# Rotary causal cross-attention without softmax, then a routed expert feed-forward layer

A Trainium2 kernel in raw Bass, and a series of changes to it. Each change is traced through the code, then its result is given.

The kernel normalises 2048 tokens in 16 tiles, runs rotary causal attention over eight units of two tiles, applies a per-head normalisation, a gate and a residual, and then sends each token through one expert. Each engine runs its own program, and hand-placed semaphores are the only ordering between them. In the attention loop PE transposes, projects and forms scores, the vector engine rotates, masks and sums heads, the scalar engine evacuates banks and splits `q` by head and `k` by group, and Pool adds the rotated halves of `k`. Buffers such as `k_groups` and `q_heads` have two slots chosen by unit parity. The counts in `ring_counts` are preset by Pool to `START`, which is 5, so that waits for an earlier unit's release pass in the first units.

## The inputs

The reference program's inputs, by name, type and shape:

~~~text
x: float32 [32, 64, 128]
ctx_1024: float32 [32, 64, 128]
L0_xattn_W_Q: float32 [16, 128, 8]
L0_xattn_W_K: float32 [16, 128, 8]
L0_xattn_W_V: float32 [16, 128, 8]
L0_xattn_g_w: float32 [128, 128]
L0_xattn_g_b: float32 [128]
L0_xattn_out_w: float32 [128, 128]
L0_xattn_out_b: float32 [128]
L0_ffn_Wg: float32 [128, 8]
L0_ffn_bg: float32 [8]
L0_ffn_W1: float32 [8, 128, 512]
L0_ffn_b1: float32 [8, 512]
L0_ffn_W2: float32 [8, 512, 128]
L0_ffn_b2: float32 [8, 128]
~~~

## The kernel

This version passes the check below. Parts that the changes do not touch are left out, as marked.

~~~python
from contextlib import ExitStack
import numpy as np
import concourse.bass as bass
from concourse import mybir
F32 = mybir.dt.float32
BF16 = mybir.dt.bfloat16
I32 = mybir.dt.int32
ALU = mybir.AluOpType
ACT = mybir.ActivationFunctionType
AX = mybir.AxisListType
P = 128
BATCH, SEQ, D = 32, 64, 128
HEADS, HD = 16, 8
TOKENS = BATCH * SEQ
TILES = TOKENS // P
UNIT = 2 * P
UNITS = TOKENS // UNIT
UB = UNIT // SEQ
GROUPS = 4
GH = HEADS // GROUPS
Q = 32
QUARTER = TOKENS // 4
QT = TILES // 4
EXPERTS, HIDDEN = 8, 512
HC = HIDDEN // P
SLOT_TILES = TILES + EXPERTS - 1
ROW = 2 * D + 1
EPS = 1e-5
RING = 12
NO_TOKEN = 1 << 16
CONST_PARTS = [("ident", P), ("rotary", 4 * SEQ), ("causal", SEQ), ("head_in_group", GH),
# ... lines 32 to 35 left out
for _name, _width in CONST_PARTS:
    CONST_AT[_name] = (_at, _width)
    _at += _width
CONST_WIDTH = _at
EARLY_CONSTS = CONST_AT["head_mean"][0]
ATTN_WEIGHTS = ["q", "q_pair_swapped", "k", "k_pair_swapped", "v_transposed", "gate", "out"]
def build(nc, x, ctx, w_attn, g_b, out_b, w_gate, b_gate, w1, b1, w2, b2, consts, out):
    stack = ExitStack()
    with stack:
        def sb(name, shape, dt=F32):
            return stack.enter_context(nc.sbuf_tensor(name, shape, dt))
        def bank(name):
            return stack.enter_context(nc.psum_tensor(name, [P, 512], F32))
        def sem(name):
            return stack.enter_context(nc.semaphore(name))
        token_rows = nc.dram_tensor("token_rows", [TOKENS, ROW], F32, kind="Internal").ap()
        cst = sb("cst", [P, CONST_WIDTH])
        wat = sb("wat", [P, len(ATTN_WEIGHTS), P])
        w_v = sb("w_v", [P, P])
        warm = sb("warm", [P, 512], BF16)
        gate_bias = sb("gate_bias", [P, 1])
        out_bias = sb("out_bias", [P, D])
        router_bias = sb("router_bias", [P, EXPERTS])
        router_w = sb("router_w", [P, Q])
        w1_all = sb("w1_all", [P, EXPERTS * HIDDEN])
        w2_all = sb("w2_all", [P, EXPERTS * HC * D])
        b1_all = sb("b1_all", [P, EXPERTS * HC])
        b2_all = sb("b2_all", [P, EXPERTS * D])
        x_all = sb("x_all", [P, TILES, D])
        x_plus_b = sb("x_plus_b", [P, TILES, D])
        stats = sb("stats", [P, TILES, 6])
        mean_var = sb("mean_var", [P, TILES, 2])
        std = sb("std", [P, TILES])
        rstd = sb("rstd", [P, TILES])
        xn = [sb(f"xn{r}", [P, 2, D]) for r in range(2)]
        ctx_in = [sb(f"ctx_in{r}", [P, 2, D]) for r in range(2)]
        xcT = [sb(f"xcT{r}", [P, 2 * UNIT]) for r in range(2)]
        q_parts = sb("q_parts", [P, 2, UNIT])
        k_parts = sb("k_parts", [P, 2, UNIT])
        q_sum = [sb(f"q_sum{r}", [P, UNIT]) for r in range(2)]
        k_sum = [sb(f"k_sum{r}", [P, UNIT]) for r in range(2)]
        q_heads = [sb(f"q_heads{r}", [P, UB, GH, SEQ]) for r in range(2)]
        k_groups = [sb(f"k_groups{r}", [P, GROUPS, UNIT]) for r in range(2)]
        v_batches = [sb(f"v_batches{r}", [P, 2, 2, P]) for r in range(2)]
        sim = [sb(f"sim{j}", [P, 2, 512]) for j in range(2)]
# ... lines 81 to 140 left out
        def const(name, *dims):
            at, width = CONST_AT[name]
            part = cst[:, at:at + width]
            if dims:
                part = part.rearrange("p (a b) -> p a b", a=dims[0])
            return part
        consts_in, late_consts_in, attn_w_in, bias_in, expert_w_in = map(
            sem, ("consts_in", "late_consts_in", "attn_w_in", "bias_in", "expert_w_in"))
        x_in = [sem(f"x_in{c}") for c in range(4)]
        ctx_ld = [sem(f"ctx_ld{r}") for r in range(2)]
        zeroed, warm_zeroed = map(sem, ("zeroed", "warm_zeroed"))
        xb_done = sem("xb_done")
        dve_step = sem("dve_step")
# ... lines 154 to 156 left out
        q_done, k_done, gv_done = map(sem, ("q_done", "k_done", "gv_done"))
        q_rotated, k_rotated, q_summed, k_summed = map(sem, ("q_rotated", "k_rotated", "q_summed", "k_summed"))
        qh_done, kg_done, gv_copied = map(sem, ("qh_done", "kg_done", "gv_copied"))
        scores_done, sim_done, av_done = map(sem, ("scores_done", "sim_done", "av_done"))
        head0_done, head_added, ret_done = map(sem, ("head0_done", "head_added", "ret_done"))
# ... lines 162 to 176 left out
        START = 4 + 1
        ring_counts = [xT_done, gv_done, scores_done, av_done, ret_done, sim_done, kg_done, qh_done,
                       slotT_copied, hidden_done, silu_done, y_done, y_biased]
        block = stack.enter_context(nc.Block())
        @block.sync
        def _(sp):
            x_tiles = x.rearrange("(t p) d -> p t d", p=P)
            ctx_units = ctx.rearrange("(m j p) d -> m p j d", p=P, j=2)
            def load_ctx(m, r):
                sp.wait_ge(xT_done, START + m - 1)
                sp.dma_start(ctx_in[r][:, :, :],
                             ctx_units[m] if isinstance(m, int)
                             else ctx_units[bass.ds(m, 1)].rearrange("m p j d -> (m p) j d")
                             ).then_inc(ctx_ld[r], 16)
            for c in range(4):
                sp.dma_start(x_all[:, QT * c:QT * c + QT, :], x_tiles[:, QT * c:QT * c + QT, :]).then_inc(x_in[c], 16)
                if c == 0:
                    load_ctx(0, 0)
                    sp.dma_start(wat[:, :, :], w_attn).then_inc(attn_w_in, 16)
            load_ctx(1, 1)
            sp.dma_start(cst[:, EARLY_CONSTS:CONST_WIDTH], consts[:, EARLY_CONSTS:CONST_WIDTH]).then_inc(late_consts_in, 16)
            for m in range(2, UNITS):
                load_ctx(m, m % 2)
            sp.dma_start(w1_all[:, :], w1).then_inc(expert_w_in, 16)
            sp.dma_start(w2_all[:, :], w2).then_inc(expert_w_in, 16)
            sp.dma_start(b1_all[:, :], b1).then_inc(expert_w_in, 16)
            sp.dma_start(b2_all[:, :], b2.partition_broadcast(P)).then_inc(expert_w_in, 16)
            row_tiles = token_rows.rearrange("(t p) r -> p t r", p=P)
            for c in range(4):
                sp.wait_ge(xn2_done, c + 1)
                sp.dma_start(row_tiles[:, QT * c:QT * c + QT, 0:2 * D], rows[:, QT * c:QT * c + QT, :]
                             ).then_inc(rows_out, 16)
            sp.wait_ge(weight_done, 1)
            with nc.allow_non_contiguous_dma(reason="one weight per token"):
                sp.dma_start(row_tiles[:, :, 2 * D:ROW], top_weight[:, :].unsqueeze(2)).then_inc(weights_out, 16)
        @block.gpsimd
        def _(pool):
            for count in ring_counts:
                pool.sem_inc(count, START)
            for r in range(2):
                pool.memset(k_groups[r][:, :, :], 0.0).then_inc(zeroed, 1)
                pool.memset(v_batches[r][:, :, :, :], 0.0).then_inc(zeroed, 1)
            def add_k(m, r):
                pool.wait_ge(k_rotated, m + 1)
                pool.wait_ge(kg_done, START + m - 1)
                pool.tensor_tensor(k_sum[r][:, :], k_parts[:, 0, :], k_parts[:, 1, :], ALU.add).then_inc(k_summed, 1)
            add_k(0, 0)
            pool.wait_ge(bias_in, 64)
            for c in range(4):
                pool.wait_ge(x_in[c], 16)
                tiles = slice(QT * c, QT * c + QT)
                pool.tensor_tensor(x_plus_b[:, tiles, :], x_all[:, tiles, :],
                                   out_bias[:, :].unsqueeze(1).broadcast_to([P, QT, D]), ALU.add).then_inc(xb_done, 1)
                if c == 0:
                    add_k(1, 1)
            with pool.Fori(0, (UNITS - 2) // 2) as n:
                for r in range(2):
                    add_k(2 * n + 2 + r, r)
            for c in range(4):
                cols = slice(QUARTER * c, QUARTER * c + QUARTER)
                pool.wait_ge(ret_done, START + QT * (c + 1))
                pool.wait_ge(gv_copied, 2 * (c + 1))
                pool.tensor_tensor(ret_gate[:, cols], retT[:, cols], gateT[:, cols], ALU.mult).then_inc(ret_gated, 1)
            last_row = pool.to_reg(TOKENS - 1)
            pool.wait_ge(indices_done, 1)
            pool.wait_ge(rows_out, 64)
            pool.wait_ge(weights_out, 16)
            def gather(i):
                u = i % RING
                if i >= RING:
                    pool.wait_ge(scattered[u], 16 * (i // RING))
                pool.indirect_dma_start(out=got_rows[u][:, :], out_offset=None, in_=token_rows[:, :],
                                        in_offset=bass.IndirectOffsetOnAxis(ap=indices[:, 0, i:i + 1], axis=0),
                                        bounds_check=last_row, oob_is_err=False).then_inc(got[u], 16)
            def scatter(i):
                pool.wait_ge(out_done, i + 1)
                pool.indirect_dma_start(out=out[:, :],
                                        out_offset=bass.IndirectOffsetOnAxis(ap=indices[:, 1, i:i + 1], axis=0),
                                        in_=got_rows[i % RING][:, 0:D], in_offset=None,
                                        bounds_check=last_row, oob_is_err=False).then_inc(scattered[i % RING], 16)
            AHEAD = RING - 2
            for i in range(AHEAD):
                gather(i)
            for i in range(SLOT_TILES):
                if i + AHEAD < SLOT_TILES:
                    gather(i + AHEAD)
                scatter(i)
            for u in range(RING):
                pool.wait_ge(scattered[u], 16 * len(range(u, SLOT_TILES, RING)))
        @block.scalar
        def _(act):
            act.dma_start(cst[:, 0:EARLY_CONSTS], consts[:, 0:EARLY_CONSTS]).then_inc(consts_in, 16)
            act.dma_start(gate_bias[:, :], g_b).then_inc(bias_in, 16)
            act.dma_start(out_bias[:, :], out_b.partition_broadcast(P)).then_inc(bias_in, 16)
            act.dma_start(router_bias[:, :], b_gate.partition_broadcast(P)).then_inc(bias_in, 16)
            act.dma_start(router_w[:, :], w_gate).then_inc(bias_in, 16)
            def roots(tiles, step):
                act.wait_ge(var_done, step)
                nc.scalar.activation(std[:, tiles], rstd[:, tiles], ACT.Sqrt).then_inc(std_done, 1)
            roots(slice(0, QT), 1)
            act.wait_ge(wv_done, 1)
            nc.scalar.activation(w_v[:, :], bank_gv[:, 0:P], ACT.Copy).then_inc(wv_copied, 1)
            act.wait_ge(bias_in, 64)
            act.wait_ge(consts_in, 16)
            act.wait_ge(zeroed, 4)
            head_mask = const("head_in_group")
            def copy_transposed(m, r):
                act.wait_ge(xT_done, START + m + 1)
                act.wait_ge(gv_done, START + m - 1)
                nc.scalar.activation(xcT[r][:, :], bank_t[:, :], ACT.Copy).then_inc(xcT_done, 1)
            def split_q(m, r):
                act.wait_ge(q_summed, m + 1)
                act.wait_ge(scores_done, START + 4 * (m - 1))
                for h in range(GH):
                    last = nc.scalar.activation(q_heads[r][:, :, h, :], q_sum[r][:, :].rearrange("p (b i) -> p b i", b=UB),
                                                ACT.Copy, scale=head_mask[:, h:h + 1])
                last.then_inc(qh_done, 1)
            def split_k(m, r):
                act.wait_ge(k_summed, m + 1)
                act.wait_ge(scores_done, START + 4 * (m - 1))
                for g in range(GROUPS):
                    last = nc.scalar.activation(k_groups[r][Q * g:Q * g + Q, g, :], k_sum[r][Q * g:Q * g + Q, :], ACT.Copy)
                last.then_inc(kg_done, 1)
            def gate_and_values(m, r):
                act.wait_ge(gv_done, START + m + 1)
                act.wait_ge(av_done, START + 2 * (m - 1))
                nc.scalar.activation(gateT[:, bass.ds(m * UNIT, UNIT)], bank_gv[:, 0:UNIT], ACT.Silu,
                                     bias=gate_bias[:, 0:1])
                values = bank_gv[:, UNIT:2 * UNIT].rearrange("p (j f) -> p j f", j=2)
                nc.scalar.activation(v_batches[r][0:64, :, 0, :], values[0:64], ACT.Copy)
                nc.scalar.activation(v_batches[r][64:128, :, 1, :], values[64:128], ACT.Copy).then_inc(gv_copied, 1)
            def first_head(m, j):
                tile = 2 * m + j
                act.wait_ge(av_done, START + tile + 1)
                act.wait_ge(ret_done, START + tile)
                nc.scalar.activation(ret_sum[j][:, 0, :].rearrange("p (b i) -> p b i", b=2),
                                     bank_o[j][:, :].rearrange("p (b h i) -> p b h i", b=2, h=GH)[:, :, 0, :],
                                     ACT.Copy, scale=head_mask[:, 0:1]).then_inc(head0_done, 1)
            def unit(m, r, more=True):
                if more:
                    copy_transposed(m + 1, 1 - r)
                first_head(m, 0)
                if more:
                    split_q(m + 1, 1 - r)
                    split_k(m + 1, 1 - r)
                    gate_and_values(m + 1, 1 - r)
                first_head(m, 1)
            copy_transposed(0, 0)
            roots(slice(QT, TILES), 2)
            nc.scalar.activation(std[:, 0:1], std[:, 0:1], ACT.Silu)
            split_q(0, 0)
            split_k(0, 0)
            gate_and_values(0, 0)
            with act.Fori(0, (UNITS - 2) // 2) as n:
                for r in range(2):
                    unit(2 * n + r, r)
            unit(UNITS - 2, 0)
            unit(UNITS - 1, 1, more=False)
            for c in range(4):
                cols = slice(QUARTER * c, QUARTER * c + QUARTER)
                act.wait_ge(ret_done, START + QT * (c + 1))
                act.wait_ge(xb_done, c + 1)
                nc.scalar.activation(squares[:, cols], retT[:, cols], ACT.Square).then_inc(squared, 1)
            act.wait_ge(hvar_eps, 1)
            nc.scalar.activation(head_std[:, :], head_var[:, :], ACT.Sqrt).then_inc(hstd_done, 1)
            def copy_xn2T(c):
                act.wait_ge(xn2T_done, c + 1)
                nc.scalar.activation(xn2T[:, QUARTER * c:QUARTER * c + QUARTER], bank_s[c % 2][:, :], ACT.Copy
                                     ).then_inc(xn2T_copied, 1)
            for c in range(4):
                act.wait_ge(var2_done, c + 1)
                nc.scalar.activation(std2[:, QT * c:QT * c + QT], var_eps2[:, QT * c:QT * c + QT], ACT.Sqrt
                                     ).then_inc(std2_done, 1)
                if c >= 1:
# ... lines 351 to 356 left out
            def silu(i, r):
                e = act.value_load(tile_expert[0:1, bass.ds(i, 1)], min_val=0, max_val=EXPERTS - 1)
                act.wait_ge(hidden_done, START + i + 1)
                act.wait_ge(y_done, START + i - 1)
                h_bank = (bank_q, bank_k)[r]
                for c in range(HC):
                    last = nc.scalar.activation(hiddenT[r][:, c, :], h_bank[:, P * c:P * c + P], ACT.Silu,
                                                bias=b1_all[:, bass.ds(e * HC + c, 1)])
                last.then_inc(silu_done, 1)
# ... lines 366 to 368 left out
        def _(dve):
            steps = [0]
            def chain(ins):
                steps[0] += 1
                ins.then_inc(dve_step, 1)
                dve.wait_ge(dve_step, steps[0])
            nc.vector.memset(warm[:, :], 0.0).then_inc(warm_zeroed, 1)
            def statistics(first, end):
                for t in range(first, end):
                    if t % QT == 0:
                        dve.wait_ge(x_in[t // QT], 16)
                    last = nc.vector.bn_stats(stats[:, t, :], x_all[:, t, :])
                return last
            def variances(first, end):
                for t in range(first, end):
                    last = nc.vector.bn_aggr(mean_var[:, t, :], stats[:, t, :])
                chain(last)
                nc.vector.tensor_scalar(rstd[:, first:end], mean_var[:, first:end, 1], EPS, None, ALU.add
                                        ).then_inc(var_done, 1)
            def invert_std(first, end, step):
                dve.wait_ge(std_done, step)
                nc.vector.reciprocal(rstd[:, first:end], std[:, first:end]).then_inc(rstd_done, 1)
                dve.wait_ge(rstd_done, step)
            chain(statistics(0, QT))
            variances(0, QT)
            statistics(QT, 2 * QT)
            invert_std(0, QT, 1)
            rotary = const("rotary", 4)
            causal = const("causal").unsqueeze(1).broadcast_to([P, 2 * GH, SEQ])
            head_mask = const("head_in_group")
            def normalise(m, r):
                dve.wait_ge(xT_done, START + m - 1)
                for j in range(2):
                    tile = 2 * m + j
                    last = nc.vector.tensor_scalar(
                        xn[r][:, j, :], x_all[:, bass.ds(tile, 1), :].rearrange("p a d -> p (a d)"),
                        mean_var[:, bass.ds(tile, 1), 0:1].rearrange("p a b -> p (a b)"),
                        rstd[:, bass.ds(tile, 1)], ALU.subtract, ALU.mult)
                last.then_inc(xn_done, 1)
            def rotate(parts, bank, table):
                return nc.vector.tensor_tensor(
                    parts[:, :, :].rearrange("p s (b i) -> p s b i", b=UB),
                    bank[:, :].rearrange("p (s b i) -> p s b i", s=2, b=UB),
                    rotary[:, table:table + 2, :].unsqueeze(2).broadcast_to([P, 2, UB, SEQ]), ALU.mult)
            def rotate_qk(m, r):
                dve.wait_ge(q_done, m + 1)
                dve.wait_ge(q_summed, m)
                rotate(q_parts, bank_q, 0).then_inc(q_rotated, 1)
                dve.wait_ge(k_done, m + 1)
                dve.wait_ge(k_summed, m)
                rotate(k_parts, bank_k, 2).then_inc(k_rotated, 1)
                dve.wait_ge(q_rotated, m + 1)
                dve.wait_ge(qh_done, START + m - 1)
                nc.vector.tensor_tensor(q_sum[r][:, :], q_parts[:, 0, :], q_parts[:, 1, :], ALU.add
                                        ).then_inc(q_summed, 1)
            def mask_scores(m, j):
                tile = 2 * m + j
                for gp in range(2):
                    dve.wait_ge(scores_done, START + 4 * m + 2 * j + gp + 1)
                    if gp == 0:
                        dve.wait_ge(av_done, START + tile)
                    nc.vector.tensor_tensor(sim[j][:, gp, :].rearrange("p (h i) -> p h i", i=SEQ),
                                            bank_s[gp][:, :].rearrange("p (h i) -> p h i", i=SEQ),
                                            causal, ALU.mult).then_inc(sim_done, 1)
            def add_heads(m, j):
                tile = 2 * m + j
                products = bank_o[j][:, :].rearrange("p (b h i) -> p b h i", b=2, h=GH)
                dve.wait_ge(head0_done, tile + 1)
                for h in range(1, GH):
                    if h > 1:
                        dve.wait_ge(head_added, 2 * tile + h - 1)
                    before = ret_sum[j][:, h - 1, :].rearrange("p (b i) -> p b i", b=2)
                    after = ret_sum[j][:, h, :] if h < GH - 1 else retT[:, bass.ds(tile * P, P)]
                    ins = nc.vector.scalar_tensor_tensor(
                        out=after.rearrange("p (b i) -> p b i", b=2), in0=products[:, :, h, :],
                        scalar=head_mask[:, h:h + 1], in1=before, op0=ALU.mult, op1=ALU.add)
                    ins.then_inc(head_added if h < GH - 1 else ret_done, 1)
            def unit(m, r, more=1):
                mask_scores(m, 0)
                if more:
                    rotate_qk(m + 1, 1 - r)
                add_heads(m, 0)
                mask_scores(m, 1)
                if more == 2 or more is True:
                    normalise(m + 2, r)
                add_heads(m, 1)
            normalise(0, 0)
            normalise(1, 1)
            chain(statistics(2 * QT, TILES))
            variances(QT, TILES)
            dve.wait_ge(consts_in, 16)
            rotate_qk(0, 0)
            invert_std(QT, TILES, 2)
            with dve.Fori(0, (UNITS - 2) // 2) as n:
                for r in range(2):
                    unit(2 * n + r, r, more=2)
            unit(UNITS - 2, 0, more=1)
            unit(UNITS - 1, 1, more=0)
            dve.wait_ge(hvar_done, 1)
            nc.vector.tensor_scalar(head_var[:, :], bank_t[:, :], EPS, None, ALU.add).then_inc(hvar_eps, 1)
            dve.wait_ge(hstd_done, 1)
            nc.vector.reciprocal(head_rstd[:, :], head_std[:, :]).then_inc(hrstd_done, 1)
            def close_attention(c):
                dve.wait_ge(spread_done, c + 1)
                dve.wait_ge(ret_gated, c + 1)
                if c >= 2:
                    dve.wait_ge(proj_done, c - 1)
                nc.vector.tensor_tensor(attn[c % 2][:, :], (bank_q, bank_k)[c % 2][:, :],
                                        ret_gate[:, QUARTER * c:QUARTER * c + QUARTER], ALU.mult
                                        ).then_inc(attn_done, 1)
            def residual(c):
                tiles = slice(QT * c, QT * c + QT)
                dve.wait_ge(proj_done, c + 1)
                dve.wait_ge(xb_done, c + 1)
# ... lines 483 to 485 left out
                dve.wait_ge(x1_done, c + 1)
                for t in range(QT * c, QT * c + QT):
                    last = nc.vector.bn_stats(stats2[:, t, :], rows[:, t, D:2 * D])
                chain(last)
                for t in range(QT * c, QT * c + QT):
                    last = nc.vector.bn_aggr(mean_var2[:, t, :], stats2[:, t, :])
                chain(last)
                nc.vector.tensor_scalar(var_eps2[:, tiles], mean_var2[:, tiles, 1], EPS, None, ALU.add
                                        ).then_inc(var2_done, 1)
            def normalise2(c):
                tiles = slice(QT * c, QT * c + QT)
                dve.wait_ge(std2_done, c + 1)
                chain(nc.vector.reciprocal(rstd2[:, tiles], std2[:, tiles]))
                for t in range(QT * c, QT * c + QT):
                    last = nc.vector.tensor_scalar(rows[:, t, 0:D], rows[:, t, D:2 * D], mean_var2[:, t, 0:1],
                                                   rstd2[:, t:t + 1], ALU.subtract, ALU.mult)
                last.then_inc(xn2_done, 1)
# ... lines 503 to 515 left out
            dve.wait_ge(logits_turned, 1)
            turned = bank_t[:, :].rearrange("p (k c e) -> p c k e", k=QT, c=4)[:, :, :, 0:EXPERTS]
            chain(nc.vector.tensor_tensor(
                logits[:, :, :].rearrange("p (c k) e -> p c k e", c=4), turned,
                router_bias[:, :].unsqueeze(1).unsqueeze(1).broadcast_to([P, 4, QT, EXPERTS]), ALU.add))
            chain(nc.vector.tensor_reduce(top[:, :], logits[:, :, :], AX.X, ALU.max))
            top_b = top[:, :].unsqueeze(2).broadcast_to(te)
# ... lines 523 to 582 left out
            def fetch_w1(i, r):
                e = dve.value_load(tile_expert[0:1, bass.ds(i, 1)], min_val=0, max_val=EXPERTS - 1)
                dve.wait_ge(hidden_done, START + i - 1)
                nc.vector.tensor_copy(w1_now[r][:, :], w1_all[:, bass.ds(e * HIDDEN, HIDDEN)]).then_inc(w1_copied, 1)
            def copy_slotT(i, r):
                dve.wait_ge(slotT_done, i + 1)
                dve.wait_ge(hidden_done, START + i - 1)
                nc.vector.tensor_copy(slotT[r][:, :], bank_s[r][:, 0:P]).then_inc(slotT_copied, 1)
            def finish(i, r, u):
                e = dve.value_load(tile_expert[0:1, bass.ds(i, 1)], min_val=0, max_val=EXPERTS - 1)
                dve.wait_ge(y_done, START + i + 1)
                nc.vector.tensor_tensor(y_bias[r][:, :], bank_o[r][:, 0:D], b2_all[:, bass.ds(e * D, D)], ALU.add
                                        ).then_inc(y_biased, 1)
                dve.wait_ge(y_biased, START + i + 1)
                nc.vector.scalar_tensor_tensor(out=got_rows[u][:, 0:D], in0=y_bias[r][:, :],
                                               scalar=got_rows[u][:, 2 * D:ROW], in1=got_rows[u][:, D:2 * D],
                                               op0=ALU.mult, op1=ALU.add).then_inc(out_done, 1)
            for i in range(2):
                fetch_w1(i, i)
                copy_slotT(i, i)
            for i in range(SLOT_TILES):
                if i + 2 < SLOT_TILES:
                    fetch_w1(i + 2, i % 2)
                    copy_slotT(i + 2, i % 2)
                finish(i, i % 2, i % RING)
        @block.tensor
        def _(pe):
            mm = nc.tensor.matmul
            ident = const("ident")
            def keep_warm(n):
                for _ in range(n):
                    mm(bank_s[0][:, :], warm[:, 0:P], warm[:, :], start=True, stop=True)
            pe.wait_ge(warm_zeroed, 1)
            keep_warm(9)
            pe.wait_ge(consts_in, 16)
            pe.wait_ge(attn_w_in, 16)
            mm(bank_gv[:, 0:P], wat[:, 4, :], const("centre"), start=True, stop=True).then_inc(wv_done, 1)
            def turn(m, r, round_):
                pe.wait_ge(xn_done, m + 1)
                pe.wait_ge(ctx_ld[r], 16 * (round_ + 1))
                pe.wait_ge(xcT_done, m)
                for s, src in enumerate((xn[r], ctx_in[r])):
                    for j in range(2):
                        at = s * UNIT + j * P
                        last = nc.tensor.transpose(bank_t[:, at:at + P], src[:, j, :], ident)
                last.then_inc(xT_done, 1)
            def project_qk(m, r):
                pe.wait_ge(xcT_done, m + 1)
                for bank, w, src, free, done in ((bank_q, 0, 0, q_rotated, q_done), (bank_k, 2, UNIT, k_rotated, k_done)):
                    pe.wait_ge(free, m)
                    for s in range(2):
                        last = mm(bank[:, s * UNIT:s * UNIT + UNIT], wat[:, w + s, :], xcT[r][:, src:src + UNIT],
                                  start=True, stop=True)
                    last.then_inc(done, 1)
            def project_gv(m, r):
                pe.wait_ge(gv_copied, m)
                mm(bank_gv[:, 0:UNIT], wat[:, 5, :], xcT[r][:, 0:UNIT], start=True, stop=True)
                for j in range(2):
                    last = mm(bank_gv[:, UNIT + P * j:UNIT + P * j + P],
                              xcT[r][:, UNIT + P * j:UNIT + P * j + P], w_v[:, :], start=True, stop=True)
                last.then_inc(gv_done, 1)
            def scores(m, r, j):
                if j == 0:
                    pe.wait_ge(qh_done, START + m + 1)
                    pe.wait_ge(kg_done, START + m + 1)
                for gp in range(2):
                    pe.wait_ge(sim_done, START + 4 * m + 2 * j + gp - 1)
                    for b in range(2):
                        for gi in range(2):
                            at = j * P + b * SEQ
                            last = mm(bank_s[gp][SEQ * b:SEQ * b + SEQ, 256 * gi:256 * gi + 256],
                                      k_groups[r][:, 2 * gp + gi, at:at + SEQ],
                                      q_heads[r][:, 2 * j + b, :, :].rearrange("p h i -> p (h i)"),
                                      start=True, stop=True)
                    last.then_inc(scores_done, 1)
            def products(m, r, j):
                tile = 2 * m + j
                if j == 0:
                    pe.wait_ge(gv_copied, m + 1)
                pe.wait_ge(sim_done, START + 4 * m + 2 * j + 2)
                pe.wait_ge(ret_done, START + tile)
                for b in range(2):
                    for g in range(GROUPS):
                        last = mm(bank_o[j][Q * g:Q * g + Q, 256 * b:256 * b + 256],
                                  v_batches[r][:, j, b, Q * g:Q * g + Q],
                                  sim[j][:, g // 2, 256 * (g % 2):256 * (g % 2) + 256], start=True, stop=True)
                last.then_inc(av_done, 1)
            def unit(m, r, next_round, more=True):
                if more:
                    turn(m + 1, 1 - r, next_round)
                scores(m, r, 0)
                if more:
                    project_qk(m + 1, 1 - r)
                products(m, r, 0)
                scores(m, r, 1)
                if more:
                    project_gv(m + 1, 1 - r)
                products(m, r, 1)
            turn(0, 0, 0)
            project_qk(0, 0)
            pe.wait_ge(wv_copied, 1)
            project_gv(0, 0)
            with pe.Fori(0, (UNITS - 2) // 2) as n:
                unit(2 * n, 0, n)
                unit(2 * n + 1, 1, n + 1)
            unit(UNITS - 2, 0, UNITS // 2 - 1)
            unit(UNITS - 1, 1, 0, more=False)
            pe.wait_ge(late_consts_in, 16)
            pe.wait_ge(xcT_done, UNITS)
            for c in range(4):
                pe.wait_ge(squared, c + 1)
                last = mm(bank_t[Q * c:Q * c + Q, :], const("head_mean"), squares[:, QUARTER * c:QUARTER * c + QUARTER],
                          start=True, stop=True)
            last.then_inc(hvar_done, 1)
            def spread(c):
                if c >= 2:
                    pe.wait_ge(attn_done, c - 1)
                mm((bank_q, bank_k)[c % 2][:, :], const("spread", 4)[:, c, :], head_rstd[:, :],
                   start=True, stop=True).then_inc(spread_done, 1)
            def project_out(c):
                pe.wait_ge(attn_done, c + 1)
                if c >= 2:
                    pe.wait_ge(x1_done, c - 1)
                for t in range(QT):
                    last = mm(bank_o[c % 2][:, P * t:P * t + P], attn[c % 2][:, P * t:P * t + P], wat[:, 6, :],
                              start=True, stop=True)
                last.then_inc(proj_done, 1)
            def turn_xn2(c):
                pe.wait_ge(xn2_done, c + 1)
                if c >= 2:
                    pe.wait_ge(xn2T_copied, c - 1)
                for t in range(QT):
                    last = nc.tensor.transpose(bank_s[c % 2][:, P * t:P * t + P], rows[:, QT * c + t, 0:D], ident)
                last.then_inc(xn2T_done, 1)
            def route(c):
                pe.wait_ge(xn2T_copied, c + 1)
                return mm(bank_gv[Q * c:Q * c + Q, :], router_w[:, :], xn2T[:, QUARTER * c:QUARTER * c + QUARTER],
                          start=True, stop=True)
            pe.wait_ge(bias_in, 64)
            pe.wait_ge(hrstd_done, 1)
            spread(0)
# ... lines 724 to 737 left out
            pe.wait_ge(logitsT_copied, 1)
            for k in range(QT):
                last = nc.tensor.transpose(bank_t[:, P * k:P * k + P], logitsT[:, P * k:P * k + P], ident)
            last.then_inc(logits_turned, 1)
# ... lines 742 to 752 left out
            def turn_rows(i, r, u, round_):
                pe.wait_ge(got[u], 16 * (round_ + 1))
                pe.wait_ge(slotT_copied, START + i - 1)
                nc.tensor.transpose(bank_s[r][:, 0:P], got_rows[u][:, 0:D], ident).then_inc(slotT_done, 1)
            def first_layer(i, r):
                pe.wait_ge(slotT_copied, START + i + 1)
                pe.wait_ge(w1_copied, i + 1)
                pe.wait_ge(silu_done, START + i - 1)
                for c in range(HC):
                    last = mm((bank_q, bank_k)[r][:, P * c:P * c + P], w1_now[r][:, P * c:P * c + P], slotT[r][:, :],
                              start=True, stop=True)
                last.then_inc(hidden_done, 1)
            def second_layer(i, r):
                e = pe.value_load(tile_expert[0:1, bass.ds(i, 1)], min_val=0, max_val=EXPERTS - 1)
                pe.wait_ge(silu_done, START + i + 1)
                pe.wait_ge(y_biased, START + i - 1)
                for c in range(HC):
                    last = mm(bank_o[r][:, 0:D], hiddenT[r][:, c, :], w2_all[:, bass.ds((e * HC + c) * D, D)],
                              start=(c == 0), stop=(c == HC - 1))
                last.then_inc(y_done, 1)
# ... lines 773 to 781 left out
def constants():
# ... lines 783 to 805 left out
    full = {
# ... lines 807 to 815 left out
        "iota": np.tile(p, (P, 1)),
        "tile_no": np.tile(np.arange(TILES), (P, 1)),
        "expert_rank": np.tile(EXPERTS - np.arange(EXPERTS), (P, 1)),
        "tile_edge": np.tile(P * np.arange(TILES), (P, 1)),
        "not_first_tile": np.tile(np.arange(EXPERTS * TILES) % TILES != 0, (P, 1)),
# ... lines 821 to 827 left out
def kernel(x, ctx_1024, L0_xattn_W_Q, L0_xattn_W_K, L0_xattn_W_V, L0_xattn_g_w, L0_xattn_g_b, L0_xattn_out_w,
# ... lines 829 to 831 left out
    def per_head(w):
        return np.asarray(w).transpose(1, 0, 2).reshape(D, D)
# ... lines 834 to 838 left out
    arrays = {
# ... lines 840 to 842 left out
        "g_b": np.asarray(L0_xattn_g_b).reshape(D, 1),
        "out_b": np.asarray(L0_xattn_out_b),
        "w_gate": router,
        "b_gate": np.asarray(L0_ffn_bg),
        "w1": np.asarray(L0_ffn_W1).transpose(1, 0, 2).reshape(D, EXPERTS * HIDDEN),
        "b1": np.asarray(L0_ffn_b1).reshape(EXPERTS * HC, P).T,
# ... lines 849 to 854 left out
    for name, a in arrays.items():
        ins[f"in_{name}"] = np.ascontiguousarray(a)
        args.append(nc.dram_tensor(f"in_{name}", a.shape, mybir.dt.from_np(a.dtype), kind="ExternalInput").ap())
    out = nc.dram_tensor("out", (TOKENS, D), F32, kind="ExternalOutput").ap()
# ... lines 859 to 862 left out
~~~

## The check

Each version is built for the chip and then run in the instruction-level simulator with its race detector on. The run must end, and the outputs must be finite and agree with the reference within bounds. A version can fail by a data race (a PSUM bank conflict among them), a semaphore race, a deadlock, NaN or inf, wrong values, a read of memory that it has not written, or a refusal by the build. The simulator fills memory that was never written with NaN and refuses most reads of bytes that still belong to an earlier tile.

## Change 1, to the kernel above

~~~diff
--- before.py
+++ after.py
@@ -266,14 +266,16 @@
         @block.scalar
         def _(act):
             act.dma_start(cst[:, 0:EARLY_CONSTS], consts[:, 0:EARLY_CONSTS]).then_inc(consts_in, 16)
+            act.wait_ge(warm_zeroed, 1)
+            nc.scalar.activation(std[:, 0:1], warm[:, 0:1], ACT.Sqrt)
             act.dma_start(gate_bias[:, :], g_b).then_inc(bias_in, 16)
-            act.dma_start(out_bias[:, :], out_b.partition_broadcast(P)).then_inc(bias_in, 16)
-            act.dma_start(router_bias[:, :], b_gate.partition_broadcast(P)).then_inc(bias_in, 16)
-            act.dma_start(router_w[:, :], w_gate).then_inc(bias_in, 16)
             def roots(tiles, step):
                 act.wait_ge(var_done, step)
                 nc.scalar.activation(std[:, tiles], rstd[:, tiles], ACT.Sqrt).then_inc(std_done, 1)
             roots(slice(0, QT), 1)
+            act.dma_start(out_bias[:, :], out_b.partition_broadcast(P)).then_inc(bias_in, 16)
+            act.dma_start(router_bias[:, :], b_gate.partition_broadcast(P)).then_inc(bias_in, 16)
+            act.dma_start(router_w[:, :], w_gate).then_inc(bias_in, 16)
             act.wait_ge(wv_done, 1)
             nc.scalar.activation(w_v[:, :], bank_gv[:, 0:P], ACT.Copy).then_inc(wv_copied, 1)
             act.wait_ge(bias_in, 64)
@@ -323,9 +325,8 @@
                 first_head(m, 1)
             copy_transposed(0, 0)
             roots(slice(QT, TILES), 2)
-            nc.scalar.activation(std[:, 0:1], std[:, 0:1], ACT.Silu)
+            nc.scalar.activation(warm[:, 0:1], warm[:, 0:1], ACT.Silu)
             split_q(0, 0)
-            split_k(0, 0)
             gate_and_values(0, 0)
             with act.Fori(0, (UNITS - 2) // 2) as n:
                 for r in range(2):
@@ -391,7 +392,6 @@
                 dve.wait_ge(rstd_done, step)
             chain(statistics(0, QT))
             variances(0, QT)
-            statistics(QT, 2 * QT)
             invert_std(0, QT, 1)
             rotary = const("rotary", 4)
             causal = const("causal").unsqueeze(1).broadcast_to([P, 2 * GH, SEQ])
@@ -454,11 +454,16 @@
                 add_heads(m, 1)
             normalise(0, 0)
             normalise(1, 1)
-            chain(statistics(2 * QT, TILES))
+            chain(statistics(QT, TILES))
             variances(QT, TILES)
             dve.wait_ge(consts_in, 16)
             rotate_qk(0, 0)
             invert_std(QT, TILES, 2)
+            dve.wait_ge(k_summed, 1)
+            dve.wait_ge(zeroed, 4)
+            for g in range(GROUPS):
+                last = nc.vector.tensor_copy(k_groups[0][Q * g:Q * g + Q, g, :], k_sum[0][Q * g:Q * g + Q, :])
+            last.then_inc(kg_done, 1)
             with dve.Fori(0, (UNITS - 2) // 2) as n:
                 for r in range(2):
                     unit(2 * n + r, r, more=2)
@@ -613,7 +618,7 @@
                 for _ in range(n):
                     mm(bank_s[0][:, :], warm[:, 0:P], warm[:, :], start=True, stop=True)
             pe.wait_ge(warm_zeroed, 1)
-            keep_warm(9)
+            keep_warm(14)
             pe.wait_ge(consts_in, 16)
             pe.wait_ge(attn_w_in, 16)
             mm(bank_gv[:, 0:P], wat[:, 4, :], const("centre"), start=True, stop=True).then_inc(wv_done, 1)
@@ -678,6 +683,7 @@
                 if more:
                     project_gv(m + 1, 1 - r)
                 products(m, r, 1)
+            keep_warm(6)
             turn(0, 0, 0)
             project_qk(0, 0)
             pe.wait_ge(wv_copied, 1)
~~~

The change adds an early Sqrt into `std[:, 0:1]`, turns the Silu onto `warm`, defers three bias loads, merges the later `statistics` calls, moves unit 0's `k_groups` copy to the vector engine and adds `keep_warm` matmuls. Two things are to be checked: whether the two Sqrt writes of `std[:, 0:1]` are ordered, and whether the Silu's write to `warm` is ordered after every `keep_warm` read.

The added `nc.scalar.activation(std[:, 0:1], warm[:, 0:1], ACT.Sqrt)` raises no semaphore. `roots(slice(0, QT), 1)` then writes `std[:, 0:4]`, column 0 included, after `act.wait_ge(var_done, step)` with step 1. The vector engine raises `var_done` after `statistics(0, QT)` and `variances(0, QT)`, which wait for `x_in[0]` and for its own `dve_step`, never for the scalar engine. No wait carries the first Sqrt's completion to the second. Consecutive ACTIVATEs can overlap, so issuing the second does not show that the first has completed, and the two writes of column 0 are unordered.

`keep_warm(14)` and `keep_warm(6)` both stand before `turn(0, 0, 0)` on PE. The Trainium skill, "TensorE: Matmul & The Clock Gate", states that MATMULs, of which a transpose is one, complete in program order. The last transpose raises `xT_done` from 5 to 6, after all 20 `keep_warm` matmuls, and `copy_transposed(0, 0)` waits for 6 before the Silu. That write is ordered.

The version breaks much earlier, where `roots` writes `std` over the unsynchronised first Sqrt: a data race.

Verdict: it fails with a data race.

Result: the version failed with a data race.

~~~text
RaceCondition: Single-core race (core 0)
WRITE(std) without proper synchronization with prior op WRITE(std) which is Activation instruction #2, but this WRITE is only synchronized with Activation instructions through #0.
Prior Instruction I-258 : ACT Activation wait:S[warm_zeroed]>=1 out=[dt.float32@std_set:[[16, 128], [1, 1]]] in=[dt.bfloat16@warm_set:[[512, 128], [1, 1]], 0, 1, 0] func=ActivationFunctionType.Sqrt 
Current Instruction I-261 : ACT Activation wait:S[var_done]>=1 out=[dt.float32@std_set:[[16, 128], [1, 4]]] in=[dt.float32@rstd_set:[[16, 128], [1, 4]], 0, 1, 0] func=ActivationFunctionType.Sqrt  update:S[std_done]++1
~~~

## Change 2, to the kernel above

~~~diff
--- before.py
+++ after.py
@@ -53,6 +53,7 @@
         wat = sb("wat", [P, len(ATTN_WEIGHTS), P])
         w_v = sb("w_v", [P, P])
         warm = sb("warm", [P, 512], BF16)
+        unused = sb("unused", [P, 4])
         gate_bias = sb("gate_bias", [P, 1])
         out_bias = sb("out_bias", [P, D])
         router_bias = sb("router_bias", [P, EXPERTS])
@@ -266,14 +267,16 @@
         @block.scalar
         def _(act):
             act.dma_start(cst[:, 0:EARLY_CONSTS], consts[:, 0:EARLY_CONSTS]).then_inc(consts_in, 16)
+            act.wait_ge(warm_zeroed, 1)
+            nc.scalar.activation(unused[:, 0:1], warm[:, 0:1], ACT.Sqrt)
             act.dma_start(gate_bias[:, :], g_b).then_inc(bias_in, 16)
-            act.dma_start(out_bias[:, :], out_b.partition_broadcast(P)).then_inc(bias_in, 16)
-            act.dma_start(router_bias[:, :], b_gate.partition_broadcast(P)).then_inc(bias_in, 16)
-            act.dma_start(router_w[:, :], w_gate).then_inc(bias_in, 16)
             def roots(tiles, step):
                 act.wait_ge(var_done, step)
                 nc.scalar.activation(std[:, tiles], rstd[:, tiles], ACT.Sqrt).then_inc(std_done, 1)
             roots(slice(0, QT), 1)
+            act.dma_start(out_bias[:, :], out_b.partition_broadcast(P)).then_inc(bias_in, 16)
+            act.dma_start(router_bias[:, :], b_gate.partition_broadcast(P)).then_inc(bias_in, 16)
+            act.dma_start(router_w[:, :], w_gate).then_inc(bias_in, 16)
             act.wait_ge(wv_done, 1)
             nc.scalar.activation(w_v[:, :], bank_gv[:, 0:P], ACT.Copy).then_inc(wv_copied, 1)
             act.wait_ge(bias_in, 64)
@@ -323,9 +326,8 @@
                 first_head(m, 1)
             copy_transposed(0, 0)
             roots(slice(QT, TILES), 2)
-            nc.scalar.activation(std[:, 0:1], std[:, 0:1], ACT.Silu)
+            nc.scalar.activation(unused[:, 1:2], warm[:, 0:1], ACT.Silu)
             split_q(0, 0)
-            split_k(0, 0)
             gate_and_values(0, 0)
             with act.Fori(0, (UNITS - 2) // 2) as n:
                 for r in range(2):
@@ -391,7 +393,6 @@
                 dve.wait_ge(rstd_done, step)
             chain(statistics(0, QT))
             variances(0, QT)
-            statistics(QT, 2 * QT)
             invert_std(0, QT, 1)
             rotary = const("rotary", 4)
             causal = const("causal").unsqueeze(1).broadcast_to([P, 2 * GH, SEQ])
@@ -459,6 +460,11 @@
             dve.wait_ge(consts_in, 16)
             rotate_qk(0, 0)
             invert_std(QT, TILES, 2)
+            dve.wait_ge(k_summed, 1)
+            dve.wait_ge(zeroed, 4)
+            for g in range(GROUPS):
+                last = nc.vector.tensor_copy(k_groups[0][Q * g:Q * g + Q, g, :], k_sum[0][Q * g:Q * g + Q, :])
+            last.then_inc(kg_done, 1)
             with dve.Fori(0, (UNITS - 2) // 2) as n:
                 for r in range(2):
                     unit(2 * n + r, r, more=2)
@@ -613,7 +619,7 @@
                 for _ in range(n):
                     mm(bank_s[0][:, :], warm[:, 0:P], warm[:, :], start=True, stop=True)
             pe.wait_ge(warm_zeroed, 1)
-            keep_warm(9)
+            keep_warm(14)
             pe.wait_ge(consts_in, 16)
             pe.wait_ge(attn_w_in, 16)
             mm(bank_gv[:, 0:P], wat[:, 4, :], const("centre"), start=True, stop=True).then_inc(wv_done, 1)
@@ -678,6 +684,7 @@
                 if more:
                     project_gv(m + 1, 1 - r)
                 products(m, r, 1)
+            keep_warm(6)
             turn(0, 0, 0)
             project_qk(0, 0)
             pe.wait_ge(wv_copied, 1)
~~~

The change gives the table warm-ups an `unused` buffer, defers three bias loads, removes `statistics(QT, 2 * QT)`, moves unit 0's `k_groups` copy to the vector engine and adds `keep_warm` matmuls. Two things are to be checked: whether `kg_done` increments from two engines arrive in unit order, and whether every tile of `stats` that `variances(QT, TILES)` reads has been written.

`kg_done` starts at 5 and the scalar engine's `split_k(0, 0)` is gone, so the vector engine's copy raises it to 6 for unit 0. `split_k(1, 1)` waits for `k_summed` at 2. Pool's `add_k(1, 1)` needs `k_rotated` at 2, which the vector engine raises inside its loop, behind the copy and behind `mask_scores(0, 0)`. That call waits for scores which PE starts only at `kg_done` of 6. The increments therefore arrive in unit order.

`TILES` is 16 and `QT` is 4. `stats` is filled by `chain(statistics(0, QT))`, tiles 0 to 3, and by `chain(statistics(2 * QT, TILES))`, tiles 8 to 15. The removed call covered tiles 4 to 7. `variances(QT, TILES)` follows directly and runs `nc.vector.bn_aggr(mean_var[:, t, :], stats[:, t, :])` for t from 4 to 15.

Its first `bn_aggr` reads `stats` for tile 4, which no `bn_stats` has written by then. The bytes are still uninitialised, so the version reads memory that it has not written, before the vector engine enters its attention loop.

Verdict: it reads memory that it has not written, or goes out of bounds.

Result: the version read memory that it had not written, or went out of bounds.

~~~text
RuntimeError: Attempt to read data for sbuf tensor stats (id: 21) accessed memory that's uninitialized
~~~

## Change 3, to the kernel above

~~~diff
--- before.py
+++ after.py
@@ -53,6 +53,7 @@
         wat = sb("wat", [P, len(ATTN_WEIGHTS), P])
         w_v = sb("w_v", [P, P])
         warm = sb("warm", [P, 512], BF16)
+        unused = sb("unused", [P, 4])
         gate_bias = sb("gate_bias", [P, 1])
         out_bias = sb("out_bias", [P, D])
         router_bias = sb("router_bias", [P, EXPERTS])
@@ -194,6 +195,9 @@
                     load_ctx(0, 0)
                     sp.dma_start(wat[:, :, :], w_attn).then_inc(attn_w_in, 16)
             load_ctx(1, 1)
+            sp.dma_start(out_bias[:, :], out_b.partition_broadcast(P)).then_inc(bias_in, 16)
+            sp.dma_start(router_bias[:, :], b_gate.partition_broadcast(P)).then_inc(bias_in, 16)
+            sp.dma_start(router_w[:, :], w_gate).then_inc(bias_in, 16)
             sp.dma_start(cst[:, EARLY_CONSTS:CONST_WIDTH], consts[:, EARLY_CONSTS:CONST_WIDTH]).then_inc(late_consts_in, 16)
             for m in range(2, UNITS):
                 load_ctx(m, m % 2)
@@ -266,19 +270,15 @@
         @block.scalar
         def _(act):
             act.dma_start(cst[:, 0:EARLY_CONSTS], consts[:, 0:EARLY_CONSTS]).then_inc(consts_in, 16)
+            act.wait_ge(warm_zeroed, 1)
+            nc.scalar.activation(unused[:, 0:1], warm[:, 0:1], ACT.Sqrt)
             act.dma_start(gate_bias[:, :], g_b).then_inc(bias_in, 16)
-            act.dma_start(out_bias[:, :], out_b.partition_broadcast(P)).then_inc(bias_in, 16)
-            act.dma_start(router_bias[:, :], b_gate.partition_broadcast(P)).then_inc(bias_in, 16)
-            act.dma_start(router_w[:, :], w_gate).then_inc(bias_in, 16)
             def roots(tiles, step):
                 act.wait_ge(var_done, step)
                 nc.scalar.activation(std[:, tiles], rstd[:, tiles], ACT.Sqrt).then_inc(std_done, 1)
             roots(slice(0, QT), 1)
             act.wait_ge(wv_done, 1)
             nc.scalar.activation(w_v[:, :], bank_gv[:, 0:P], ACT.Copy).then_inc(wv_copied, 1)
-            act.wait_ge(bias_in, 64)
-            act.wait_ge(consts_in, 16)
-            act.wait_ge(zeroed, 4)
             head_mask = const("head_in_group")
             def copy_transposed(m, r):
                 act.wait_ge(xT_done, START + m + 1)
@@ -391,7 +391,6 @@
                 dve.wait_ge(rstd_done, step)
             chain(statistics(0, QT))
             variances(0, QT)
-            statistics(QT, 2 * QT)
             invert_std(0, QT, 1)
             rotary = const("rotary", 4)
             causal = const("causal").unsqueeze(1).broadcast_to([P, 2 * GH, SEQ])
@@ -454,11 +453,16 @@
                 add_heads(m, 1)
             normalise(0, 0)
             normalise(1, 1)
-            chain(statistics(2 * QT, TILES))
+            chain(statistics(QT, TILES))
             variances(QT, TILES)
             dve.wait_ge(consts_in, 16)
             rotate_qk(0, 0)
             invert_std(QT, TILES, 2)
+            dve.wait_ge(k_summed, 1)
+            dve.wait_ge(zeroed, 4)
+            for g in range(GROUPS):
+                last = nc.vector.tensor_copy(k_groups[0][Q * g:Q * g + Q, g, :], k_sum[0][Q * g:Q * g + Q, :])
+            last.then_inc(kg_done, 1)
             with dve.Fori(0, (UNITS - 2) // 2) as n:
                 for r in range(2):
                     unit(2 * n + r, r, more=2)
@@ -613,7 +617,7 @@
                 for _ in range(n):
                     mm(bank_s[0][:, :], warm[:, 0:P], warm[:, :], start=True, stop=True)
             pe.wait_ge(warm_zeroed, 1)
-            keep_warm(9)
+            keep_warm(11)
             pe.wait_ge(consts_in, 16)
             pe.wait_ge(attn_w_in, 16)
             mm(bank_gv[:, 0:P], wat[:, 4, :], const("centre"), start=True, stop=True).then_inc(wv_done, 1)
@@ -678,6 +682,7 @@
                 if more:
                     project_gv(m + 1, 1 - r)
                 products(m, r, 1)
+            keep_warm(2)
             turn(0, 0, 0)
             project_qk(0, 0)
             pe.wait_ge(wv_copied, 1)
~~~

The change moves three bias loads to the sync queue, removes three scalar-engine waits, merges the later `statistics` calls, adds a vector-engine copy into `k_groups[0]` and adjusts the warm-ups. Two things are to be checked: whether `gate_bias`, `head_in_group` and the zeroed buffers are ready when the scalar engine uses them, and whether `k_groups[0]` and `kg_done` are updated once per unit, in order.

PE waits for `consts_in` before the matmul that raises `wv_done`, and the scalar engine waits for `wv_done`, so `head_in_group` is loaded. Pool raises `k_summed` in `add_k(0, 0)`, behind its four memsets. By the Trainium skill, "GPSIMD Engine Reference", each core starts an instruction after its share of the one before and completion needs all eight, so `split_k`'s wait covers the zeroed buffers. `gate_bias` has no such path: Pool waits for `bias_in` only after `add_k(0, 0)`, and PE after its loop. `gate_and_values(0, 0)` reads it unordered.

`split_k(0, 0)` remains, and the vector engine copies the same blocks into `k_groups[0]` after `k_summed` at 1 and `zeroed` at 4. Its latest count from the scalar engine, `std_done` at 2, precedes `split_k(0, 0)`. `kg_done` also goes from 5 to 7 for unit 0, releasing unit 1's `scores` early.

The same `k_summed` count releases both writers, while the `gate_bias` read stands behind all four `split_k` ACTIVATEs. The two writes of `k_groups[0]` are met first and race.

Verdict: it fails with a data race.

Result: the version failed with a data race.

~~~text
RaceCondition: Single-core race (core 0)
WRITE(k_groups0) without proper synchronization with prior op WRITE(k_groups0) which is Activation instruction #13, but this WRITE is only synchronized with Activation instructions through #7.
Prior Instruction I-281 : ACT Activation wait:S[scores_done]>=1 out=[dt.float32@k_groups0_set:[[1024, 32], [1, 256]]] in=[dt.float32@k_sum0_set:[[256, 32], [1, 256]], 0, 1, 0] func=ActivationFunctionType.Copy 
Current Instruction I-1433 : DVE TensorCopy wait:S[zeroed]>=4 out=[dt.float32@k_groups0_set:[[1024, 32], [1, 256]]] in=[dt.float32@k_sum0_set:[[256, 32], [1, 256]]] 
~~~

## Change 4, to the kernel above

~~~diff
--- before.py
+++ after.py
@@ -53,6 +53,7 @@
         wat = sb("wat", [P, len(ATTN_WEIGHTS), P])
         w_v = sb("w_v", [P, P])
         warm = sb("warm", [P, 512], BF16)
+        unused = sb("unused", [P, 4])
         gate_bias = sb("gate_bias", [P, 1])
         out_bias = sb("out_bias", [P, D])
         router_bias = sb("router_bias", [P, EXPERTS])
@@ -266,14 +267,16 @@
         @block.scalar
         def _(act):
             act.dma_start(cst[:, 0:EARLY_CONSTS], consts[:, 0:EARLY_CONSTS]).then_inc(consts_in, 16)
+            act.wait_ge(warm_zeroed, 1)
+            nc.scalar.activation(unused[:, 0:1], warm[:, 0:1], ACT.Sqrt)
             act.dma_start(gate_bias[:, :], g_b).then_inc(bias_in, 16)
-            act.dma_start(out_bias[:, :], out_b.partition_broadcast(P)).then_inc(bias_in, 16)
-            act.dma_start(router_bias[:, :], b_gate.partition_broadcast(P)).then_inc(bias_in, 16)
-            act.dma_start(router_w[:, :], w_gate).then_inc(bias_in, 16)
             def roots(tiles, step):
                 act.wait_ge(var_done, step)
                 nc.scalar.activation(std[:, tiles], rstd[:, tiles], ACT.Sqrt).then_inc(std_done, 1)
             roots(slice(0, QT), 1)
+            act.dma_start(out_bias[:, :], out_b.partition_broadcast(P)).then_inc(bias_in, 16)
+            act.dma_start(router_bias[:, :], b_gate.partition_broadcast(P)).then_inc(bias_in, 16)
+            act.dma_start(router_w[:, :], w_gate).then_inc(bias_in, 16)
             act.wait_ge(wv_done, 1)
             nc.scalar.activation(w_v[:, :], bank_gv[:, 0:P], ACT.Copy).then_inc(wv_copied, 1)
             act.wait_ge(bias_in, 64)
@@ -323,9 +326,8 @@
                 first_head(m, 1)
             copy_transposed(0, 0)
             roots(slice(QT, TILES), 2)
-            nc.scalar.activation(std[:, 0:1], std[:, 0:1], ACT.Silu)
+            nc.scalar.activation(unused[:, 1:2], warm[:, 0:1], ACT.Silu)
             split_q(0, 0)
-            split_k(0, 0)
             gate_and_values(0, 0)
             with act.Fori(0, (UNITS - 2) // 2) as n:
                 for r in range(2):
@@ -391,7 +393,6 @@
                 dve.wait_ge(rstd_done, step)
             chain(statistics(0, QT))
             variances(0, QT)
-            statistics(QT, 2 * QT)
             invert_std(0, QT, 1)
             rotary = const("rotary", 4)
             causal = const("causal").unsqueeze(1).broadcast_to([P, 2 * GH, SEQ])
@@ -454,11 +455,16 @@
                 add_heads(m, 1)
             normalise(0, 0)
             normalise(1, 1)
-            chain(statistics(2 * QT, TILES))
+            chain(statistics(QT, TILES))
             variances(QT, TILES)
             dve.wait_ge(consts_in, 16)
             rotate_qk(0, 0)
             invert_std(QT, TILES, 2)
+            dve.wait_ge(k_summed, 1)
+            dve.wait_ge(zeroed, 4)
+            for g in range(GROUPS):
+                last = nc.vector.tensor_copy(k_groups[0][Q * g:Q * g + Q, g, :], k_sum[0][Q * g:Q * g + Q, :])
+            last.then_inc(kg_done, 1)
             with dve.Fori(0, (UNITS - 2) // 2) as n:
                 for r in range(2):
                     unit(2 * n + r, r, more=2)
@@ -613,7 +619,7 @@
                 for _ in range(n):
                     mm(bank_s[0][:, :], warm[:, 0:P], warm[:, :], start=True, stop=True)
             pe.wait_ge(warm_zeroed, 1)
-            keep_warm(9)
+            keep_warm(14)
             pe.wait_ge(consts_in, 16)
             pe.wait_ge(attn_w_in, 16)
             mm(bank_gv[:, 0:P], wat[:, 4, :], const("centre"), start=True, stop=True).then_inc(wv_done, 1)
~~~

The change gives the table warm-ups an `unused` buffer, defers three bias loads, merges the later `statistics` calls into one, moves unit 0's `k_groups` copy to the vector engine and lengthens `keep_warm`. Two things are to be checked: whether `stats` is complete for all tiles that `variances(QT, TILES)` reads, and whether the vector engine's `kg_done` increment is ordered before the first one from `split_k`.

With `QT` 4 and `TILES` 16, `statistics(0, QT)` writes `stats` for tiles 0 to 3 and `statistics(QT, TILES)` writes tiles 4 to 15, waiting for `x_in[1]`, `x_in[2]` and `x_in[3]` at tiles 4, 8 and 12. `chain` waits for the last `bn_stats` through `dve_step`, and the vector queue is strict FIFO. `variances(QT, TILES)` then reads exactly tiles 4 to 15, so its input is complete.

`kg_done` starts at 5, and with `split_k(0, 0)` gone the copy alone raises it to 6. The copy waits for `k_summed` at 1 and `zeroed` at 4, so its source and the memset target are ready. `split_k(1, 1)` needs `k_summed` at 2, hence `k_rotated` at 2, raised after `mask_scores(0, 0)`. That call needs scores which PE starts at `kg_done` of 6. The vector increment comes first.

Reuse holds too: `add_k(2, 0)` rewrites `k_sum[0]` after `kg_done` reaches 6, and `split_k(2, 0)` rewrites `k_groups[0]` after `scores_done` reaches 9, all four increments of unit 0. The four bias loads still total 64.

Verdict: it passes the check.

Result: the version passed the check.

## Change 5, on top of change 4

~~~diff
--- before.py
+++ after.py
@@ -195,6 +195,9 @@
                     load_ctx(0, 0)
                     sp.dma_start(wat[:, :, :], w_attn).then_inc(attn_w_in, 16)
             load_ctx(1, 1)
+            sp.dma_start(out_bias[:, :], out_b.partition_broadcast(P)).then_inc(bias_in, 16)
+            sp.dma_start(router_bias[:, :], b_gate.partition_broadcast(P)).then_inc(bias_in, 16)
+            sp.dma_start(router_w[:, :], w_gate).then_inc(bias_in, 16)
             sp.dma_start(cst[:, EARLY_CONSTS:CONST_WIDTH], consts[:, EARLY_CONSTS:CONST_WIDTH]).then_inc(late_consts_in, 16)
             for m in range(2, UNITS):
                 load_ctx(m, m % 2)
@@ -274,14 +277,8 @@
                 act.wait_ge(var_done, step)
                 nc.scalar.activation(std[:, tiles], rstd[:, tiles], ACT.Sqrt).then_inc(std_done, 1)
             roots(slice(0, QT), 1)
-            act.dma_start(out_bias[:, :], out_b.partition_broadcast(P)).then_inc(bias_in, 16)
-            act.dma_start(router_bias[:, :], b_gate.partition_broadcast(P)).then_inc(bias_in, 16)
-            act.dma_start(router_w[:, :], w_gate).then_inc(bias_in, 16)
             act.wait_ge(wv_done, 1)
             nc.scalar.activation(w_v[:, :], bank_gv[:, 0:P], ACT.Copy).then_inc(wv_copied, 1)
-            act.wait_ge(bias_in, 64)
-            act.wait_ge(consts_in, 16)
-            act.wait_ge(zeroed, 4)
             head_mask = const("head_in_group")
             def copy_transposed(m, r):
                 act.wait_ge(xT_done, START + m + 1)
@@ -325,6 +322,9 @@
                     gate_and_values(m + 1, 1 - r)
                 first_head(m, 1)
             copy_transposed(0, 0)
+            act.wait_ge(bias_in, 64)
+            act.wait_ge(consts_in, 16)
+            act.wait_ge(zeroed, 4)
             roots(slice(QT, TILES), 2)
             nc.scalar.activation(unused[:, 1:2], warm[:, 0:1], ACT.Silu)
             split_q(0, 0)
@@ -619,7 +619,7 @@
                 for _ in range(n):
                     mm(bank_s[0][:, :], warm[:, 0:P], warm[:, :], start=True, stop=True)
             pe.wait_ge(warm_zeroed, 1)
-            keep_warm(14)
+            keep_warm(9)
             pe.wait_ge(consts_in, 16)
             pe.wait_ge(attn_w_in, 16)
             mm(bank_gv[:, 0:P], wat[:, 4, :], const("centre"), start=True, stop=True).then_inc(wv_done, 1)
~~~

The change moves three bias loads to the sync queue, places the scalar engine's waits on `bias_in`, `consts_in` and `zeroed` after `copy_transposed(0, 0)`, and shortens `keep_warm`. Two things are to be checked: whether the scalar-engine work now ahead of those waits uses nothing they guard, and whether all four `bias_in` loads can be issued and land without depending on an engine that waits for them.

Ahead of the moved waits the scalar engine still runs the `w_v` copy and now also `copy_transposed(0, 0)`. The first reads `bank_gv` after `wv_done` at 1. The second reads `bank_t` after `xT_done` at 6 and writes `xcT[0]`; its `gv_done` threshold of 4 is below the preset 5. `head_mask = const("head_in_group")` only forms a slice. The mask is first read in `split_q(0, 0)`, and `gate_bias` and `v_batches` are first used in `gate_and_values(0, 0)`, both after the waits. Nothing guarded is touched early.

`bias_in` receives 16 from `gate_bias` on the scalar queue and 48 from the three sync loads. The total is exactly 64, so the threshold means that all four have landed. `gate_bias` is issued behind `warm_zeroed`, raised by the vector engine's first memset.

The sync loads stand behind `load_ctx(1, 1)`, which waits for `xT_done` at 5. Pool's preset supplies that at the head of its program, before `pool.wait_ge(bias_in, 64)`. The first `load_ctx` that needs a real transpose, for unit 2, comes after the three loads. No load stands behind a wait for `bias_in`.

Verdict: it passes the check.

Result: the version passed the check.
